# A change to a kernel

A Trainium2 kernel in raw Bass. Each change is traced through the code before it is run; then its result is given, and at the end why.

## The kernel

This version passes the check below. Parts that the changes do not touch are left out, as marked.

~~~python
from contextlib import ExitStack
import concourse.bass as bass
from concourse import mybir
F32 = mybir.dt.float32
F32R = mybir.dt.float32r
BF16 = mybir.dt.bfloat16
I32 = mybir.dt.int32
U32 = mybir.dt.uint32
ALU = mybir.AluOpType
ACT = mybir.ActivationFunctionType
AX = mybir.AxisListType
C = 128
B, N = 8, 256
TOK = B * N
H, D = 16, 8
MLP = 4 * C
G = H // 2
CH = 512
NC = TOK // CH
BC = CH // N
KT = N // 128
WARM = (8, 2)
VW = D + 1
EPS = 1e-6
MASKED = -float(2 ** 100)
ONES_BF16 = 0x3F803F80
Q_PARTS = [0, 0, 0, 1, 1, 2]
K_PARTS = [0, 1, 2, 0, 1, 0]
SLOTS = len(Q_PARTS)
HEAD_ROWS = D * SLOTS
ROW_MASK = 2 * HEAD_ROWS
ROW_MAX = ROW_MASK + 1
HALVES = 2 * B
UNITS = B * G
MT = MLP // C
LEAD = 8
P_LN_SUM, P_INVERSE_SUM, P_OVER_SUM, P_PROJECT, P_SQUARE, P_MEAN, P_LN_NORM, P_INVERSE_NORM, P_NORM, P_SHIFT, \
    P_SECOND_PART = (7, 8, 9, 10, 12, 13, 15, 16, 17, 19, 22)
RING = 3
LAG = 2
AT_INVERSE_SUM, AT_OVER_SUM, AT_PROJECT, AT_RESIDUAL, AT_SQUARE, AT_MEAN, AT_GUARD, AT_INVERSE_NORM, AT_NORM, \
    AT_SHIFT, AT_SECOND_PART = (3, 3, 5, 5, 6, 7, 7, 8, 8, 9, 9)
OUT_LAG = 3
SPLIT_PAIRS = NC * MLP // C - 2
GB = OUT_LAG + 1
V_NORM, V_SCALE_B, V_SHIFT_B, V_PROJ_B, V_B2, V_B1 = 0, 1, 2, 3, 4, 5
NVEC = V_B1 + 2 * MLP // C
def turn_position(k):
    return 4 * k + 4
def project_position(c):
    return BC * G * (c + 1) + LEAD + P_PROJECT
def square_position(c):
    return BC * G * (c + 1) + LEAD + P_MEAN
# ... lines 54 to 62 left out
ITEMS = ring_items()
SLOTS_MLP = list(range(AT_PROJECT + 1)) + ["project"] + list(range(AT_PROJECT + 1, AT_MEAN + 1)) + ["square"] + \
    list(range(AT_MEAN + 1, NC * MT))
def item(*what):
    return ITEMS.index(what)
def build(nc, x_t, small, mask, front_w, back_w, out_t):
    q_rows = nc.dram_tensor("q_rows", [C, SLOTS, TOK], BF16).ap()
    k_rows = nc.dram_tensor("k_rows", [C, SLOTS, TOK], BF16).ap()
    o_rows = nc.dram_tensor("o_rows", [B, H, 32, N], F32).ap()
    ctx = ExitStack()
    with ctx:
        def sb(name, shape, dt=F32):
            return ctx.enter_context(nc.sbuf_tensor(name, shape, dt))
        def sem(name):
            return ctx.enter_context(nc.semaphore(name))
# ... lines 78 to 82 left out
        scale_w, shift_w, qkv_w = front[:, 0:C], front[:, C:2 * C], front[:, 2 * C:5 * C]
# ... lines 84 to 89 left out
        ones_row = sb("ones_row", [1, CH], BF16)
        zero_row = sb("zero_row", [1, C], BF16)
        words = sb("words", [C, 2])
# ... lines 93 to 99 left out
        mask_add = sb("mask_add", [B, N], BF16)
# ... lines 101 to 106 left out
        rest = sb("rest", [C, 2, 2, CH])
        parts = sb("parts", [C, 2, 2, 3, CH], BF16)
        v_all = sb("v_all", [C, B, KT, H, VW])
        neg_max = sb("neg_max", [C, 2, KT, G // 2, 2])
        max_parts = sb("max_parts", [C, 2, KT, 2, G // 2, 2], BF16)
        max_rows = sb("max_rows", [2 * G, 2, N], BF16)
        p_exp = sb("p_exp", [C, 4, 2, KT, N])
        o_sb = sb("o_sb", [C, 2, CH])
# ... lines 115 to 121 left out
        silu = xn
        with ExitStack() as stacks:
            k_stack = stacks.enter_context(nc.sbuf_tensor("k_stack", [C, NC, G, CH], BF16))
            q_stack = stacks.enter_context(nc.sbuf_tensor("q_stack", [C, NC, G, 2, CH], BF16))
        h2_hi = sb("h2_hi", [C, G // 2, CH], F32R)
        h2_lo = sb("h2_lo", [C, G // 2, CH], F32R)
        sb("k_stack_2_and_3", [C, G, CH])
        w_parts = sb("w_parts", [C, G, CH], F32R)
        gated_hi = sb("gated_hi", [C, G // 2, CH], F32R)
        gated_lo = sb("gated_lo", [C, G // 2, CH], F32R)
        sb("q_stack_2_and_3", [C, 2 * G, CH])
        bank = ctx.enter_context(nc.psum_tensor("bank", [C, 8, CH], F32))
        s_in = sem("s_in")
        s_x = [sem(f"s_x{c}") for c in range(NC)]
        s_wa = sem("s_wa")
        s_wb = sem("s_wb")
        s_const = sem("s_const")
        s_fill0 = sem("s_fill0")
        s_fill = sem("s_fill")
        s_words = sem("s_words")
        s_sig = sem("s_sig")
# ... lines 143 to 160 left out
        s_v_out = sem("s_v_out")
        s_split = [sem("s_split_q"), sem("s_split_k")]
        s_last = [sem("s_last_q"), sem("s_last_k")]
        s_qw = [sem(f"s_qw{i}") for i in range(2)]
        s_kw = [sem(f"s_kw{i}") for i in range(2)]
        s_stack = [sem(f"s_stack{c}") for c in range(NC)]
        s_a = sem("s_a")
        s_ad = sem("s_ad")
        s_mp = sem("s_mp")
        s_mr = [sem(f"s_mr{i}") for i in range(2)]
        s_b = sem("s_b")
        s_e = sem("s_e")
# ... lines 173 to 192 left out
        s_w2 = sem("s_w2")
        s_out = sem("s_out")
        s_store = sem("s_store")
        block = ctx.enter_context(nc.Block())
        @block.sync
        def _(sp):
            sp.dma_start(x_sb[:, 0:CH], x_t[:, 0:CH]).then_inc(s_x[0], 16)
            sp.dma_start(small_sb[:, :], small).then_inc(s_in, 16)
            sp.dma_start(mask_sb[:, :], mask).then_inc(s_in, 16)
            sp.dma_start(front[:, :], front_w).then_inc(s_wa, 16)
            for c in range(1, NC):
                sp.dma_start(x_sb[:, c * CH:(c + 1) * CH], x_t[:, c * CH:(c + 1) * CH]).then_inc(s_x[c], 16)
            sp.dma_start(back[:, :], back_w).then_inc(s_wb, 16)
            for c in range(NC):
                tok = slice(c * CH, (c + 1) * CH)
                if c == 0:
                    sp.wait_ge(s_const, 7)
                    sp.wait_ge(s_mask, 5)
                sp.wait_ge(*((s_fill0, 3), (s_fill, 2 * c))[c >= 1])
                for i in range(BC):
                    b = BC * c + i
                    sp.dma_start(k_stack[ROW_MASK:ROW_MASK + 1, c, :, i * N:(i + 1) * N],
                                 mask_add[b:b + 1, :].unsqueeze(1).to_broadcast([1, G, N])).then_inc(s_stack[c], 16)
                sp.dma_start(q_stack[ROW_MASK:ROW_MASK + 1, c, :, :, :].rearrange("p g r t -> p (g r) t"),
                             ones_row[:, :].unsqueeze(1).to_broadcast([1, 2 * G, CH])).then_inc(s_stack[c], 16)
                for j in range(3):
                    sp.wait_ge(*((s_part0[0], BC * (c + 1)), (s_split[0], c + 1), (s_last[0], c + 1))[j])
                    n, first = 3 - j, Q_PARTS.index(j)
                    sp.dma_start(q_rows[:, first:first + n, tok],
                                 parts[:, c % 2, 0, j:j + 1, :].to_broadcast([C, n, CH])).then_inc(s_qw[c % 2], 16)
                    sp.wait_ge((s_part0, s_split, s_last)[j][1], c + 1)
                    n, first = j + 1, (5, 3, 0)[j]
                    sp.dma_start(k_rows[:, first:first + n, tok], parts[:, c % 2, 1, 0:n, :]).then_inc(s_kw[c % 2], 16)
                sp.wait_ge(s_qw[c % 2], 48 * (c // 2 + 1))
                for par in range(2):
                    rows = q_rows[:, :, tok].rearrange("(g r d) s t -> r (d s) g t", r=2, d=D)
                    sp.dma_start(q_stack[par * HEAD_ROWS:(par + 1) * HEAD_ROWS, c, :, par, :],
                                 rows[par]).then_inc(s_stack[c], 16)
                sp.wait_ge(s_kw[c % 2], 48 * (c // 2 + 1))
                sp.dma_start(k_stack[0:2 * HEAD_ROWS, c, :, :],
                             k_rows[:, :, tok].rearrange("(g e) s t -> (e s) g t", e=2 * D)).then_inc(s_stack[c], 16)
            for k in range(HALVES):
                b, half = divmod(k, 2)
                sp.wait_ge(s_od, k + 1)
                dst = o_rows[b, 8 * half:8 * half + 8, :, :].rearrange("(q j) r t -> (j r) q t", j=4)
                sp.dma_start(dst, o_sb[:, k % 2, :].rearrange("r (q t) -> r q t", q=2)).then_inc(s_ow[k % 2], 16)
                if half:
                    for i in range(2):
                        sp.wait_ge(s_ow[i], 16 * (b + 1))
                    c, at = divmod(b, BC)
                    sp.dma_start(o_num[:, c, at * N:(at + 1) * N], o_rows[b, :, 0:D, :]).then_inc(s_or[c], 16)
                    sp.dma_start(o_den[:, c, at * N:(at + 1) * N],
                                 o_rows[b, :, D:D + 1, :].to_broadcast([H, D, N])).then_inc(s_or[c], 16)
            for b in range(B):
                c, at = b // BC, (b % BC) * N
                sp.wait_ge(s_out, b + 1)
                sp.dma_start(out_t[:, b * N:(b + 1) * N], out_sb[:, c, at:at + N]).then_inc(s_store, 16)
            sp.wait_ge(s_store, 16 * B)
        @block.gpsimd
        def _(pool):
            nc.gpsimd.memset(mean_w[:, :], 1.0 / C).then_inc(s_const, 1)
            nc.gpsimd.memset(ident[:, :], 0.0).then_inc(s_const, 1)
            nc.gpsimd.memset(eye8[:, :], 0.0).then_inc(s_const, 1)
            pool.wait_ge(s_const, 3)
            nc.gpsimd.affine_select(out=eye8[:, :], in_=eye8[:, :], compare_op=ALU.not_equal, fill=1.0, base=0,
                                    pattern=[[-1, B]], channel_multiplier=1).then_inc(s_const, 1)
            nc.gpsimd.affine_select(out=ident[:, :], in_=ident[:, :], compare_op=ALU.not_equal, fill=1.0, base=0,
                                    pattern=[[-1, C]], channel_multiplier=1).then_inc(s_const, 1)
            nc.gpsimd.memset(ones[:, :], 1.0).then_inc(s_const, 1)
            nc.gpsimd.memset(ones_row[:, :], 1.0).then_inc(s_const, 1)
            nc.gpsimd.memset(zero_row[:, :], 0.0).then_inc(s_const, 1)
            nc.gpsimd.memset(v_all[:, :, :, :, D:VW], 1.0).then_inc(s_const, 1)
            for c in range(1, NC):
                nc.gpsimd.memset(k_stack[:, c, :, :].rearrange("p g t -> p (g t)").bitcast(U32), ONES_BF16)\
                  .then_inc(s_fill, 1)
                nc.gpsimd.memset(q_stack[:, c, :, :, :].rearrange("p g r t -> p (g r t)").bitcast(U32), 0)\
                  .then_inc(s_fill, 1)
            def third_parts(c):
                for i in range(2):
                    if c >= 2:
                        pool.wait_ge((s_qw, s_kw)[i][c % 2], 48 * (c // 2))
                    pool.wait_ge(s_split[i], c + 1)
                    nc.gpsimd.tensor_tensor(parts[:, c % 2, i, 2, :], rest[:, c % 2, i, :], parts[:, c % 2, i, 1, :],
                                            ALU.subtract).then_inc(s_last[i], 1)
            third_parts(1)
            third_parts(2)
            for k in range(HALVES):
                pool.wait_ge(s_ad, item("scores", 4 * k + 3, 1) + 1)
                if k >= 2:
                    pool.wait_ge(s_a, item("turn", k - 2) + 1)
                neg = neg_max[:, k % 2, :, :, :]
                nc.gpsimd.tensor_copy(max_parts[:, k % 2, :, 0, :, :], neg).then_inc(s_mp, 1)
                pool.wait_ge(s_mp, 2 * k + 1)
                nc.gpsimd.tensor_tensor(max_parts[:, k % 2, :, 1, :, :], neg, max_parts[:, k % 2, :, 0, :, :],
                                        ALU.subtract).then_inc(s_mp, 1)
                pool.wait_ge(s_ad, item("turn", k) + 1)
                c, at = divmod(k // 2, BC)
                q0 = 4 * (k % 2)
                pool.dma_start(q_stack[ROW_MAX:ROW_MAX + 2, c, q0:q0 + 4, :, at * N:(at + 1) * N]
                               .rearrange("j g r t -> j (g r) t"), max_rows[:, k % 2, :]).then_inc(s_mr[k % 2], 16)
                if k == 0:
                    third_parts(3)
                if 6 <= k < 12:
                    i, second = divmod(k - 6, 2)
                    w = w_mlp[:, i * CH:(i + 1) * CH]
                    if k == 6:
                        pool.wait_ge(s_wb, 16)
                    if second:
                        pool.wait_ge(s_w_parts, 2 * i + 1)
                        nc.gpsimd.tensor_tensor(w_parts[:, 3 + i, :], w, w_parts[:, i, :].bitcast(F32),
                                                ALU.subtract).then_inc(s_w_parts, 1)
                    else:
                        nc.gpsimd.tensor_copy(w_parts[:, i, :], w).then_inc(s_w_parts, 1)
            for n in range(SPLIT_PAIRS):
                pool.wait_ge(s_gated_hi, n + 1)
                if n >= GB:
                    pool.wait_ge(s_w2, n - GB + 1)
                nc.gpsimd.tensor_tensor(gated_lo[:, n % GB, :], gated[:, n % GB, :], gated_hi[:, n % GB, :].bitcast(F32),
                                        ALU.subtract).then_inc(s_gated_lo, 1)
        @block.tensor
        def _(pe):
            def scale_and_shift():
                pe.wait_ge(s_wa, 16)
                pe.wait_ge(s_cond, 3)
                nc.tensor.matmul(bank[:, 0, 0:B], scale_w, cond[:, :], start=True, stop=True)
                nc.tensor.matmul(bank[:, 1, 0:B], shift_w, cond[:, :], start=True, stop=True).then_inc(s_small, 1)
            def flags_by_channel():
                pe.wait_ge(s_const, 6)
                pe.wait_ge(s_mask, 3)
                nc.tensor.matmul(bank[:, 2, 0:B], ones[:, :], any_diag[:, :], start=True, stop=True).then_inc(s_small, 1)
            def keep_clock(n):
                for _ in range(n):
                    nc.tensor.matmul(bank[:, 7, 0:C], mean_w[:, :], mean_w[:, :], start=True, stop=True)
            def mean_square(c):
# ... lines 327 to 329 left out
                nc.tensor.matmul(bank[:, 3 + c % 2, :], mean_w[:, :], sq[:, c % 2, :],
                                 start=True, stop=True).then_inc(s_ss, 1)
            def q_and_k(c):
                pe.wait_ge(s_h, BC * (c + 1))
                for i in range(2):
                    if c >= 1:
                        pe.wait_ge(s_rest[i], (BC, 1)[i] * c)
                    nc.tensor.matmul(bank[:, 5 + i, :], qkv_w[:, i * C:(i + 1) * C], h[:, c % 2, :],
                                     start=True, stop=True).then_inc(s_qk, 1)
            def values(c):
                if c >= 1:
                    pe.wait_ge(s_v_out, c)
                for t in range(CH // C):
                    mm = nc.tensor.matmul(bank[:, 7, t * C:(t + 1) * C], h[:, c % 2, t * C:(t + 1) * C],
                                          qkv_w[:, 2 * C:3 * C], start=True, stop=True)
                mm.then_inc(s_v, 1)
            def ring_bank(n):
                if n >= RING:
                    pe.wait_ge(s_ad, n - RING + 1)
                return bank[:, n % RING, :]
            def query_scores(u, par):
                b, g = divmod(u, G)
                c, at = b // BC, (b % BC) * N
                if u % (BC * G) == 0 and par == 0:
                    pe.wait_ge(s_stack[c], 16 * 6)
                scores = ring_bank(item("scores", u, par))
                for t in range(KT):
                    mm = nc.tensor.matmul(scores[:, t * N:(t + 1) * N],
                                          q_stack[:, c, g, par, at + t * 128:at + (t + 1) * 128],
                                          k_stack[:, c, g, at:at + N], start=True, stop=True)
                mm.then_inc(s_a, 1)
            def turn_maxima(k):
                turned = ring_bank(item("turn", k))
                pe.wait_ge(s_mp, 2 * (k + 1))
                for t in range(KT):
                    mm = nc.tensor.transpose(turned[0:2 * G, t * 64:(t + 1) * 64].bitcast(BF16),
                                             max_parts[:, k % 2, t, :, :, :].rearrange("p j g r -> p (j g r)"),
                                             ident[:, :])
                mm.then_inc(s_a, 1)
            def project(c):
                projected = ring_bank(item("project", c))
                if c == 0:
                    pe.wait_ge(s_wb, 16)
                pe.wait_ge(s_on, c + 1)
                nc.tensor.matmul(projected, proj_w, o_num[:, c, :], start=True, stop=True).then_inc(s_a, 1)
            def mean_square_2(c):
                squares = ring_bank(item("square", c))
                pe.wait_ge(s_sq2, c + 1)
                nc.tensor.matmul(squares, mean_w[:, :], sq2[:, c % 2, :], start=True, stop=True).then_inc(s_a, 1)
            def zero_outputs():
                pe.wait_ge(s_const, 8)
                pe.wait_ge(s_rest[1], NC)
                pe.wait_ge(s_v_out, NC)
                for i in range(2):
                    nc.tensor.matmul(bank[:, 6 + i, :], zero_row[:, :], ones_row[:, :], start=True, stop=True)
            def key_scores(u, par):
                b, g = divmod(u, G)
                c, at = b // BC, (b % BC) * N
                v = 2 * u + par
                if v % 8 == 0:
                    k = u // 4
                    pe.wait_ge(s_mr[k % 2], 16 * (k // 2 + 1))
                if v >= RING:
                    pe.wait_ge(s_e, v - RING + 1)
                for t in range(KT):
                    mm = nc.tensor.matmul(bank[:, RING + v % RING, t * N:(t + 1) * N],
                                          k_stack[:, c, g, at + t * 128:at + (t + 1) * 128],
                                          q_stack[:, c, g, par, at:at + N], start=True, stop=True)
                mm.then_inc(s_b, 1)
            def p_times_v(q, t):
                b, g = divmod(2 * q, G)
                k = q // 2
                if t == 0:
                    pe.wait_ge(s_e, 4 * q + 4)
                    if q == 0:
                        pe.wait_ge(s_const, 9)
                    if q % 2 == 0 and k >= 2:
                        pe.wait_ge(s_od, k - 1)
                for j in range(4):
                    mm = nc.tensor.matmul(bank[32 * j:32 * j + VW, 6 + k % 2, (q % 2) * N:(q % 2 + 1) * N],
                                          v_all[:, b, t, 2 * g + j, :],
                                          p_exp[:, (2 * q + j // 2) % 4, j % 2, t, :],
                                          start=(t == 0), stop=(t == KT - 1), tile_position=(0, 32 * j))
                if t == KT - 1:
                    mm.then_inc(s_pv, 1)
            def slot_banks(what):
                j = SLOTS_MLP.index(what)
# ... lines 417 to 425 left out
            def project_last():
                out = slot_banks("project")[0]
                pe.wait_ge(s_on, NC)
                nc.tensor.matmul(out, proj_w, o_num[:, NC - 1, :], start=True, stop=True).then_inc(s_proj, 1)
            def mean_square_last():
                out = slot_banks("square")[0]
                pe.wait_ge(s_sq2, NC)
                nc.tensor.matmul(out, mean_w[:, :], sq2[:, (NC - 1) % 2, :], start=True, stop=True).then_inc(s_ss2, 1)
# ... lines 434 to 448 left out
            def mlp_out(n):
# ... lines 450 to 463 left out
                pe.wait_ge(s_gated_lo, n + 1)
                nc.tensor.matmul(out, w_hi, gated_lo[:, n % GB, :], start=False, stop=(m == MT - 1)).then_inc(s_w2, 1)
            pe.wait_ge(s_const, 1)
            keep_clock(WARM[0])
# ... lines 468 to 481 left out
            for p in range(UNITS + LEAD):
                u = p - LEAD
                if p < UNITS:
                    query_scores(p, 0)
                if u >= 0:
                    key_scores(u, 0)
                if p < UNITS:
                    query_scores(p, 1)
                if u >= 0:
                    key_scores(u, 1)
                if p == 2:
                    values(3)
                if u == 0:
# ... lines 495 to 517 left out
        def _(act):
            nc.scalar.preload_act_table_set("natural_log_exp_and_others")
            def square(c):
                act.wait_ge(s_x[c], 16)
                if c >= 2:
                    act.wait_ge(s_ss, c - 1)
                nc.scalar.activation(sq[:, c % 2, :], x_sb[:, c * CH:(c + 1) * CH], ACT.Square).then_inc(s_sq, 1)
            def logarithm(t, s):
                nc.scalar.activation(t, t, ACT.Ln).then_inc(s, 1)
            def power_of_logarithm(t, exponent, s, n):
                act.wait_ge(s, n)
                nc.scalar.activation(t, t, ACT.Exp, scale=exponent).then_inc(s, 1)
            def inverse_norm(c):
                act.wait_ge(s_rs, c + 1)
                logarithm(rs[:, c, :], s_inv)
                power_of_logarithm(rs[:, c, :], -0.5, s_inv, 2 * c + 1)
            def shifted(c):
                for b in range(BC * c, BC * c + BC):
                    at = (b % BC) * N
                    act.wait_ge(s_xn, b + 1)
                    if c >= 2:
                        act.wait_ge(s_v, c - 1)
                    nc.scalar.activation(h[:, c % 2, at:at + N], xn[:, c % 2, at:at + N], ACT.Identity,
                                         bias=shift[:, b:b + 1]).then_inc(s_h, 1)
            def first_parts(c):
                if c >= 2:
                    act.wait_ge(s_qw[c % 2], 48 * (c // 2))
                    act.wait_ge(s_kw[c % 2], 48 * (c // 2))
                act.wait_ge(s_qk, 2 * c + 1)
                for i in range(BC):
                    nc.scalar.activation(parts[:, c % 2, 0, 0, i * N:(i + 1) * N], bank[:, 5, i * N:(i + 1) * N],
                                         ACT.Copy, scale=any_all[:, BC * c + i:BC * c + i + 1]).then_inc(s_part0[0], 1)
                act.wait_ge(s_qk, 2 * c + 2)
                nc.scalar.activation(parts[:, c % 2, 1, 0, :], bank[:, 6, :], ACT.Copy).then_inc(s_part0[1], 1)
            def values(c):
                act.wait_ge(s_v, c + 1)
                nc.scalar.activation(v_all[:, BC * c:BC * (c + 1), :, :, 0:D],
                                     bank[:, 7, :].rearrange("p (b t h d) -> p b t h d", b=BC, t=KT, h=H),
                                     ACT.Copy).then_inc(s_v_out, 1)
            square(0)
            act.wait_ge(s_in, 32)
            nc.scalar.activation(sig[:, :], c_sb, ACT.Exp, scale=-1.0).then_inc(s_sig, 1)
            square(1)
            inverse_norm(0)
            square(2)
            act.wait_ge(s_shift, 1)
            shifted(0)
            inverse_norm(1)
            act.wait_ge(s_any, 1)
            first_parts(0)
            shifted(1)
# ... lines 569 to 580 left out
            def drain_output(k):
                act.wait_ge(s_pv, 2 * k + 2)
                if k >= 2:
                    act.wait_ge(s_ow[k % 2], 16 * (k // 2))
                nc.scalar.activation(o_sb[:, k % 2, :], bank[:, 6 + k % 2, :], ACT.Copy).then_inc(s_od, 1)
            def ln_sum(c):
                act.wait_ge(s_or[c], 32 * BC)
                logarithm(o_den[:, c, :], s_rec)
            def inverse_sum(c):
                power_of_logarithm(o_den[:, c, :], -1.0, s_rec, 2 * c + 1)
# ... lines 591 to 595 left out
            def ln_norm_2(c):
                act.wait_ge(*((s_ad, item("square", c) + 1) if c < NC - 1 else (s_rs3, 1)))
                logarithm(rs2[:, c, :], s_inv2)
            def inverse_norm_2(c):
                power_of_logarithm(rs2[:, c, :], -0.5, s_inv2, 2 * c + 1)
# ... lines 601 to 662 left out
        def _(dve):
            nc.vector.memset(words[:, 0:1].bitcast(U32), ONES_BF16).then_inc(s_words, 1)
            nc.vector.memset(words[:, 1:2], 0.0).then_inc(s_words, 1)
            dve.wait_ge(s_words, 2)
            def words_of(rows):
                return rows.bitcast(F32).rearrange("p (s t) -> p s t", t=CH)
            word = words[:, 0:1].unsqueeze(2).to_broadcast([C, 4, CH])
            nc.vector.tensor_copy(words_of(k_stack[:, 0, :, :].rearrange("p g t -> p (g t)")), word).then_inc(s_fill0, 1)
            word = words[:, 1:2].unsqueeze(2).to_broadcast([C, 4, CH])
            for i in range(2):
                half_stack = q_stack[:, 0, i * G // 2:(i + 1) * G // 2, :, :].rearrange("p g r t -> p (g r t)")
                nc.vector.tensor_copy(words_of(half_stack), word).then_inc(s_fill0, 1)
            dve.wait_ge(s_in, 32)
            dve.wait_ge(s_sig, 1)
            nc.vector.tensor_scalar(sig[:, :], sig[:, :], 1.0, None, ALU.add).then_inc(s_cond, 1)
# ... lines 678 to 680 left out
            nc.vector.tensor_tensor(cond[:, :], c_sb, sig[:, :], ALU.mult).then_inc(s_cond, 1)
            def flags():
                nc.vector.tensor_scalar(valid[:, :], mask_sb[:, :], 0.0, None, ALU.not_equal).then_inc(s_mask, 1)
                dve.wait_ge(s_mask, 1)
                nc.vector.tensor_reduce(out=any_valid[:, :], in_=valid[:, :], axis=AX.X, op=ALU.max).then_inc(s_mask, 1)
                dve.wait_ge(s_mask, 2)
                dve.wait_ge(s_const, 5)
                nc.vector.tensor_scalar(any_diag[:, :], eye8[:, :], any_valid[:, :], None, ALU.mult).then_inc(s_mask, 1)
            def gains():
                dve.wait_ge(s_small, 1)
                nc.vector.tensor_scalar(gain[:, :], bank[:, 0, 0:B], vec[:, V_SCALE_B:V_SCALE_B + 1], 1.0,
                                        ALU.add, ALU.add).then_inc(s_gain, 1)
                nc.vector.tensor_scalar(shift[:, :], bank[:, 1, 0:B], vec[:, V_SHIFT_B:V_SHIFT_B + 1], None,
                                        ALU.add).then_inc(s_shift, 1)
                dve.wait_ge(s_gain, 1)
                nc.vector.tensor_scalar(gain[:, :], gain[:, :], 0.1, 10.0, ALU.max, ALU.min).then_inc(s_gain, 1)
                dve.wait_ge(s_gain, 2)
                nc.vector.tensor_scalar(gain[:, :], gain[:, :], vec[:, V_NORM:V_NORM + 1], None,
                                        ALU.mult).then_inc(s_gain, 1)
            def added_to_masked():
                nc.vector.tensor_scalar(valid[:, :], valid[:, :], 1.0, -MASKED, ALU.subtract, ALU.mult).then_inc(s_mask, 1)
                dve.wait_ge(s_mask, 4)
                nc.vector.tensor_scalar(mask_add[:, :], valid[:, :], any_valid[:, :], None, ALU.mult).then_inc(s_mask, 1)
            def guard(c):
                dve.wait_ge(s_ss, c + 1)
                nc.vector.tensor_scalar(rs[:, c, :], bank[:, 3 + c % 2, :], EPS * EPS, None,
                                        ALU.max).then_inc(s_rs, 1)
            def norm(c):
                if c == 0:
                    dve.wait_ge(s_gain, 3)
                dve.wait_ge(s_inv, 2 * c + 2)
                for i in range(BC):
                    b = BC * c + i
                    if c >= 2:
                        dve.wait_ge(s_h, b - 3)
                    nc.vector.scalar_tensor_tensor(out=xn[:, c % 2, i * N:(i + 1) * N],
                                                   in0=x_sb[:, b * N:(b + 1) * N], scalar=gain[:, b:b + 1],
                                                   in1=rs[:, c, i * N:(i + 1) * N],
                                                   op0=ALU.mult, op1=ALU.mult).then_inc(s_xn, 1)
            def split(c):
                q_part, k_part, rest_q, rest_k = parts[:, c % 2, 0, :, :], parts[:, c % 2, 1, :, :], *(
                    rest[:, c % 2, i, :] for i in range(2))
                if c >= 2:
                    for s in s_last:
                        dve.wait_ge(s, c - 1)
                dve.wait_ge(s_part0[0], BC * (c + 1))
                for i in range(BC):
                    at = slice(i * N, (i + 1) * N)
                    nc.vector.scalar_tensor_tensor(out=rest_q[:, at], in0=bank[:, 5, at],
                                                   scalar=any_all[:, BC * c + i:BC * c + i + 1], in1=q_part[:, 0, at],
                                                   op0=ALU.mult, op1=ALU.subtract).then_inc(s_rest[0], 1)
                dve.wait_ge(s_part0[1], c + 1)
                nc.vector.tensor_tensor(rest_k, bank[:, 6, :], k_part[:, 0, :], ALU.subtract).then_inc(s_rest[1], 1)
                dve.wait_ge(s_rest[0], BC * (c + 1))
                nc.vector.tensor_copy(q_part[:, 1, :], rest_q).then_inc(s_split[0], 1)
                dve.wait_ge(s_rest[1], c + 1)
                nc.vector.tensor_copy(k_part[:, 1, :], rest_k).then_inc(s_split[1], 1)
                if c == 0:
                    dve.wait_ge(s_split[0], 1)
                    nc.vector.tensor_tensor(q_part[:, 2, :], rest_q, q_part[:, 1, :], ALU.subtract).then_inc(s_last[0], 1)
                    dve.wait_ge(s_split[1], 1)
                    nc.vector.tensor_tensor(k_part[:, 2, :], rest_k, k_part[:, 1, :], ALU.subtract).then_inc(s_last[1], 1)
            def maxima(u):
                k, g = divmod(u, 4)
                if g == 0 and k >= 2:
                    dve.wait_ge(s_mp, 2 * (k - 1))
                for par in range(2):
                    n = item("scores", u, par)
                    dve.wait_ge(s_a, n + 1)
                    nc.vector.tensor_reduce(out=neg_max[:, k % 2, :, g, par],
                                            in_=bank[:, n % RING, :].rearrange("p (t k) -> p t k", t=KT),
                                            axis=AX.X, op=ALU.max, negate=True).then_inc(s_ad, 1)
            def turned(k):
                n = item("turn", k)
                dve.wait_ge(s_a, n + 1)
                if k >= 2:
                    dve.wait_ge(s_mr[k % 2], 16 * (k // 2))
                nc.vector.tensor_copy(max_rows[:, k % 2, :],
                                      bank[0:2 * G, n % RING, 0:2 * 64].bitcast(BF16)).then_inc(s_ad, 1)
            def drain_output(k):
                dve.wait_ge(s_pv, 2 * k + 2)
                dve.wait_ge(s_od, k)
                dve.wait_ge(s_ow[k % 2], 16 * (k // 2))
                nc.vector.tensor_copy(o_sb[:, k % 2, :], bank[:, 6 + k % 2, :]).then_inc(s_od, 1)
            def over_sum(c):
                dve.wait_ge(s_rec, 2 * c + 2)
                nc.vector.tensor_tensor(o_num[:, c, :], o_num[:, c, :], o_den[:, c, :], ALU.mult).then_inc(s_on, 1)
            def residual(c, at, done):
                nc.vector.scalar_tensor_tensor(out=y[:, c, :], in0=bank[:, at, :],
                                               scalar=vec[:, V_PROJ_B:V_PROJ_B + 1],
                                               in1=x_sb[:, c * CH:(c + 1) * CH], op0=ALU.add,
                                               op1=ALU.add).then_inc(done, 1)
            def guard_2(c, at, done):
                nc.vector.tensor_scalar(rs2[:, c, :], bank[:, at, :], EPS * EPS, None, ALU.max).then_inc(done, 1)
            def norm_2(c):
                dve.wait_ge(s_inv2, 2 * c + 2)
# ... lines 777 to 793 left out
                    nc.vector.scalar_tensor_tensor(out=out_sb[:, c, at:at + N], in0=bank[:, 6 + c % 2, at:at + N],
                                                   scalar=vec[:, V_B2:V_B2 + 1], in1=y[:, c, at:at + N],
                                                   op0=ALU.add, op1=ALU.add).then_inc(s_out, 1)
            guard(0)
            gains()
            flags()
            norm(0)
            guard(1)
            dve.wait_ge(s_small, 2)
            nc.vector.tensor_copy(any_all[:, :], bank[:, 2, 0:B]).then_inc(s_any, 1)
            guard(2)
            norm(1)
            added_to_masked()
            split(0)
            norm(2)
            guard(3)
            split(1)
# ... lines 811 to 873 left out
def kernel(x, cond_1024, mask_BxS_ik0, L0_cond_norm_w, L0_cond_scale_w, L0_cond_scale_b, L0_cond_shift_w,
# ... lines 875 to 878 left out
    from concourse.bass_utils import run_bass_kernel_spmd
    def turned(a):
        return np.ascontiguousarray(np.asarray(a).T)
    vectors = [np.asarray(v).reshape(-1, C) for v in
               (L0_cond_norm_w, L0_cond_scale_b, L0_cond_shift_b, L0_cond_proj_b, L0_cond_mlp_b2, L0_cond_mlp_b1,
                cond_1024)]
    w2 = np.asarray(L0_cond_mlp_w2).T.reshape(MT, C, C).transpose(1, 0, 2).reshape(C, MLP)
    arrays = {
        "x_t": turned(np.asarray(x).reshape(TOK, C)),
        "small": turned(np.concatenate(vectors, axis=0)),
        "mask": np.ascontiguousarray(mask_BxS_ik0),
        "front_w": turned(np.concatenate([L0_cond_scale_w, L0_cond_shift_w, L0_cond_qkv_w], axis=0)),
        "back_w": np.concatenate([turned(L0_cond_proj_w), turned(L0_cond_mlp_w1), w2], axis=1),
    }
    nc = bacc.Bacc("TRN2", target_bir_lowering=False, num_devices=1)
    args = [nc.dram_tensor(name, a.shape, mybir.dt.from_np(a.dtype), kind="ExternalInput").ap()
            for name, a in arrays.items()]
    out_t = nc.dram_tensor("out_t", (C, TOK), F32, kind="ExternalOutput").ap()
# ... lines 897 to 900 left out
~~~

## The check

Each version is built for the chip and then run in the instruction-level simulator with its race detector on. The run must end, and the outputs must be finite and agree with the reference within bounds. A version can fail by a data race, a semaphore race, a deadlock, NaN or inf, wrong values, a read of memory that it has not written, or a refusal by the build. The simulator fills memory that was never written with NaN and refuses most reads of bytes that still belong to an earlier tile. The race detector takes semaphore waits and drains, with what follows from them, as order. Queue order serves between TensorE's matmuls and transposes, except in the row-tile case below; on another engine it does not order a compute instruction's write after an earlier compute instruction's read, whatever the distance. It also counts as data races, when nothing orders them, two engines on one PSUM bank and 32-partition quadrant, reads included; two matmuls from different row tiles of one tiling mode into one bank and quadrant; and two Pool instructions in which different Q7 cores both read or both write the same 16 partitions, the cores being counted from each operand's start partition. A wait on an engine's compute instruction covers its earlier compute instructions. Most reads of SBUF or PSUM bytes last written under another tensor's name are refused, padding included.

## Change 1, to the kernel above

~~~diff
--- before.py
+++ after.py
@@ -27,9 +27,11 @@
 Q_PARTS = [0, 0, 0, 1, 1, 2]
 K_PARTS = [0, 1, 2, 0, 1, 0]
 SLOTS = len(Q_PARTS)
-HEAD_ROWS = D * SLOTS
-ROW_MASK = 2 * HEAD_ROWS
-ROW_MAX = ROW_MASK + 1
+PITCH = 8
+HEAD_ROWS = D * PITCH
+ROW_MASK = 55
+ROW_MAX = 62
+STACK_DMAS = 2 * SLOTS + BC + 1
 HALVES = 2 * B
 UNITS = B * G
 MT = MLP // C
@@ -66,8 +68,6 @@
 def item(*what):
     return ITEMS.index(what)
 def build(nc, x_t, small, mask, front_w, back_w, out_t):
-    q_rows = nc.dram_tensor("q_rows", [C, SLOTS, TOK], BF16).ap()
-    k_rows = nc.dram_tensor("k_rows", [C, SLOTS, TOK], BF16).ap()
     o_rows = nc.dram_tensor("o_rows", [B, H, 32, N], F32).ap()
     ctx = ExitStack()
     with ctx:
@@ -107,8 +107,8 @@
         rest = sb("rest", [C, 2, 2, CH])
         parts = sb("parts", [C, 2, 2, 3, CH], BF16)
         v_all = sb("v_all", [C, B, KT, H, VW])
-        neg_max = sb("neg_max", [C, 2, KT, G // 2, 2])
-        max_parts = sb("max_parts", [C, 2, KT, 2, G // 2, 2], BF16)
+        neg_max = sb("neg_max", [C, 2, KT, 2, G // 2])
+        max_parts = sb("max_parts", [C, 2, KT, 2, 2, G // 2], BF16)
         max_rows = sb("max_rows", [2 * G, 2, N], BF16)
         p_exp = sb("p_exp", [C, 4, 2, KT, N])
         o_sb = sb("o_sb", [C, 2, CH])
@@ -122,21 +122,20 @@
         silu = xn
         with ExitStack() as stacks:
             k_stack = stacks.enter_context(nc.sbuf_tensor("k_stack", [C, NC, G, CH], BF16))
-            q_stack = stacks.enter_context(nc.sbuf_tensor("q_stack", [C, NC, G, 2, CH], BF16))
+            q_stack = stacks.enter_context(nc.sbuf_tensor("q_stack", [C, NC, G, CH], BF16))
         h2_hi = sb("h2_hi", [C, G // 2, CH], F32R)
         h2_lo = sb("h2_lo", [C, G // 2, CH], F32R)
-        sb("k_stack_2_and_3", [C, G, CH])
-        w_parts = sb("w_parts", [C, G, CH], F32R)
         gated_hi = sb("gated_hi", [C, G // 2, CH], F32R)
         gated_lo = sb("gated_lo", [C, G // 2, CH], F32R)
-        sb("q_stack_2_and_3", [C, 2 * G, CH])
+        w_parts = sb("w_parts", [C, G, CH], F32R)
         bank = ctx.enter_context(nc.psum_tensor("bank", [C, 8, CH], F32))
         s_in = sem("s_in")
         s_x = [sem(f"s_x{c}") for c in range(NC)]
         s_wa = sem("s_wa")
         s_wb = sem("s_wb")
         s_const = sem("s_const")
-        s_fill0 = sem("s_fill0")
+        s_fill_k = sem("s_fill_k")
+        s_fill_q = [sem(f"s_fill_q{c}") for c in range(2)]
         s_fill = sem("s_fill")
         s_words = sem("s_words")
         s_sig = sem("s_sig")
@@ -161,8 +160,6 @@
         s_v_out = sem("s_v_out")
         s_split = [sem("s_split_q"), sem("s_split_k")]
         s_last = [sem("s_last_q"), sem("s_last_k")]
-        s_qw = [sem(f"s_qw{i}") for i in range(2)]
-        s_kw = [sem(f"s_kw{i}") for i in range(2)]
         s_stack = [sem(f"s_stack{c}") for c in range(NC)]
         s_a = sem("s_a")
         s_ad = sem("s_ad")
@@ -193,6 +190,8 @@
         s_w2 = sem("s_w2")
         s_out = sem("s_out")
         s_store = sem("s_store")
+        def words_of(rows):
+            return rows.bitcast(F32).rearrange("p (s t) -> p s t", t=CH)
         block = ctx.enter_context(nc.Block())
         @block.sync
         def _(sp):
@@ -204,33 +203,33 @@
                 sp.dma_start(x_sb[:, c * CH:(c + 1) * CH], x_t[:, c * CH:(c + 1) * CH]).then_inc(s_x[c], 16)
             sp.dma_start(back[:, :], back_w).then_inc(s_wb, 16)
             for c in range(NC):
-                tok = slice(c * CH, (c + 1) * CH)
                 if c == 0:
                     sp.wait_ge(s_const, 7)
+                if c <= 1:
+                    sp.wait_ge(s_fill_q[c], 1)
+                else:
+                    sp.wait_ge(s_fill, 2 * c - 2)
+                sp.dma_start(q_stack[ROW_MASK:C:HEAD_ROWS, c, :, :],
+                             ones_row[:, :].unsqueeze(1).to_broadcast([1, 2 * G, CH])).then_inc(s_stack[c], 16)
+                if c == 0:
                     sp.wait_ge(s_mask, 5)
-                sp.wait_ge(*((s_fill0, 3), (s_fill, 2 * c))[c >= 1])
+                if c <= 1:
+                    sp.wait_ge(s_fill_k, c + 1)
                 for i in range(BC):
                     b = BC * c + i
-                    sp.dma_start(k_stack[ROW_MASK:ROW_MASK + 1, c, :, i * N:(i + 1) * N],
-                                 mask_add[b:b + 1, :].unsqueeze(1).to_broadcast([1, G, N])).then_inc(s_stack[c], 16)
-                sp.dma_start(q_stack[ROW_MASK:ROW_MASK + 1, c, :, :, :].rearrange("p g r t -> p (g r) t"),
-                             ones_row[:, :].unsqueeze(1).to_broadcast([1, 2 * G, CH])).then_inc(s_stack[c], 16)
+                    sp.dma_start(k_stack[ROW_MASK:C:HEAD_ROWS, c, :, i * N:(i + 1) * N],
+                                 mask_add[b:b + 1, :].unsqueeze(1).to_broadcast([1, 2 * G, N])).then_inc(s_stack[c], 16)
                 for j in range(3):
                     sp.wait_ge(*((s_part0[0], BC * (c + 1)), (s_split[0], c + 1), (s_last[0], c + 1))[j])
-                    n, first = 3 - j, Q_PARTS.index(j)
-                    sp.dma_start(q_rows[:, first:first + n, tok],
-                                 parts[:, c % 2, 0, j:j + 1, :].to_broadcast([C, n, CH])).then_inc(s_qw[c % 2], 16)
+                    for slot in range(SLOTS):
+                        if Q_PARTS[slot] == j:
+                            sp.dma_start(q_stack[slot:C:PITCH, c, :, :],
+                                         parts[:, c % 2, 0, j, :]).then_inc(s_stack[c], 16)
                     sp.wait_ge((s_part0, s_split, s_last)[j][1], c + 1)
-                    n, first = j + 1, (5, 3, 0)[j]
-                    sp.dma_start(k_rows[:, first:first + n, tok], parts[:, c % 2, 1, 0:n, :]).then_inc(s_kw[c % 2], 16)
-                sp.wait_ge(s_qw[c % 2], 48 * (c // 2 + 1))
-                for par in range(2):
-                    rows = q_rows[:, :, tok].rearrange("(g r d) s t -> r (d s) g t", r=2, d=D)
-                    sp.dma_start(q_stack[par * HEAD_ROWS:(par + 1) * HEAD_ROWS, c, :, par, :],
-                                 rows[par]).then_inc(s_stack[c], 16)
-                sp.wait_ge(s_kw[c % 2], 48 * (c // 2 + 1))
-                sp.dma_start(k_stack[0:2 * HEAD_ROWS, c, :, :],
-                             k_rows[:, :, tok].rearrange("(g e) s t -> (e s) g t", e=2 * D)).then_inc(s_stack[c], 16)
+                    for slot in range(SLOTS):
+                        if K_PARTS[slot] == j:
+                            sp.dma_start(k_stack[slot:C:PITCH, c, :, :],
+                                         parts[:, c % 2, 1, j, :]).then_inc(s_stack[c], 16)
             for k in range(HALVES):
                 b, half = divmod(k, 2)
                 sp.wait_ge(s_od, k + 1)
@@ -262,19 +261,22 @@
             nc.gpsimd.memset(ones_row[:, :], 1.0).then_inc(s_const, 1)
             nc.gpsimd.memset(zero_row[:, :], 0.0).then_inc(s_const, 1)
             nc.gpsimd.memset(v_all[:, :, :, :, D:VW], 1.0).then_inc(s_const, 1)
-            for c in range(1, NC):
+            def fill(c):
                 nc.gpsimd.memset(k_stack[:, c, :, :].rearrange("p g t -> p (g t)").bitcast(U32), ONES_BF16)\
                   .then_inc(s_fill, 1)
-                nc.gpsimd.memset(q_stack[:, c, :, :, :].rearrange("p g r t -> p (g r t)").bitcast(U32), 0)\
+                nc.gpsimd.memset(q_stack[:, c, :, :].rearrange("p g t -> p (g t)").bitcast(U32), 0)\
                   .then_inc(s_fill, 1)
             def third_parts(c):
                 for i in range(2):
                     if c >= 2:
-                        pool.wait_ge((s_qw, s_kw)[i][c % 2], 48 * (c // 2))
+                        pool.wait_ge(s_stack[c - 2], 16 * STACK_DMAS)
                     pool.wait_ge(s_split[i], c + 1)
                     nc.gpsimd.tensor_tensor(parts[:, c % 2, i, 2, :], rest[:, c % 2, i, :], parts[:, c % 2, i, 1, :],
                                             ALU.subtract).then_inc(s_last[i], 1)
+            pool.wait_ge(s_last[1], 1)
+            fill(2)
             third_parts(1)
+            fill(3)
             third_parts(2)
             for k in range(HALVES):
                 pool.wait_ge(s_ad, item("scores", 4 * k + 3, 1) + 1)
@@ -288,8 +290,10 @@
                 pool.wait_ge(s_ad, item("turn", k) + 1)
                 c, at = divmod(k // 2, BC)
                 q0 = 4 * (k % 2)
-                pool.dma_start(q_stack[ROW_MAX:ROW_MAX + 2, c, q0:q0 + 4, :, at * N:(at + 1) * N]
-                               .rearrange("j g r t -> j (g r) t"), max_rows[:, k % 2, :]).then_inc(s_mr[k % 2], 16)
+                for r in range(2):
+                    first = r * HEAD_ROWS + ROW_MAX
+                    pool.dma_start(q_stack[first:first + 2, c, q0:q0 + 4, at * N:(at + 1) * N],
+                                   max_rows[G * r:G * (r + 1), k % 2, :]).then_inc(s_mr[k % 2], 16)
                 if k == 0:
                     third_parts(3)
                 if 6 <= k < 12:
@@ -347,23 +351,27 @@
                 if n >= RING:
                     pe.wait_ge(s_ad, n - RING + 1)
                 return bank[:, n % RING, :]
-            def query_scores(u, par):
+            def query_scores(u):
                 b, g = divmod(u, G)
                 c, at = b // BC, (b % BC) * N
-                if u % (BC * G) == 0 and par == 0:
-                    pe.wait_ge(s_stack[c], 16 * 6)
-                scores = ring_bank(item("scores", u, par))
+                if u % (BC * G) == 0:
+                    pe.wait_ge(s_stack[c], 16 * STACK_DMAS)
+                scores = [ring_bank(item("scores", u, r)) for r in range(2)]
                 for t in range(KT):
-                    mm = nc.tensor.matmul(scores[:, t * N:(t + 1) * N],
-                                          q_stack[:, c, g, par, at + t * 128:at + (t + 1) * 128],
-                                          k_stack[:, c, g, at:at + N], start=True, stop=True)
-                mm.then_inc(s_a, 1)
+                    for r in range(2):
+                        rows = slice(r * HEAD_ROWS, r * HEAD_ROWS + ROW_MAX)
+                        mm = nc.tensor.matmul(scores[r][:, t * N:(t + 1) * N],
+                                              q_stack[rows, c, g, at + t * 128:at + (t + 1) * 128],
+                                              k_stack[rows, c, g, at:at + N], start=True, stop=True,
+                                              tile_position=(r * HEAD_ROWS, 0))
+                        if t == KT - 1:
+                            mm.then_inc(s_a, 1)
             def turn_maxima(k):
                 turned = ring_bank(item("turn", k))
                 pe.wait_ge(s_mp, 2 * (k + 1))
                 for t in range(KT):
                     mm = nc.tensor.transpose(turned[0:2 * G, t * 64:(t + 1) * 64].bitcast(BF16),
-                                             max_parts[:, k % 2, t, :, :, :].rearrange("p j g r -> p (j g r)"),
+                                             max_parts[:, k % 2, t, :, :, :].rearrange("p r j g -> p (r j g)"),
                                              ident[:, :])
                 mm.then_inc(s_a, 1)
             def project(c):
@@ -382,20 +390,24 @@
                 pe.wait_ge(s_v_out, NC)
                 for i in range(2):
                     nc.tensor.matmul(bank[:, 6 + i, :], zero_row[:, :], ones_row[:, :], start=True, stop=True)
-            def key_scores(u, par):
+            def key_scores(u):
                 b, g = divmod(u, G)
                 c, at = b // BC, (b % BC) * N
-                v = 2 * u + par
-                if v % 8 == 0:
+                v = 2 * u
+                if u % 4 == 0:
                     k = u // 4
-                    pe.wait_ge(s_mr[k % 2], 16 * (k // 2 + 1))
-                if v >= RING:
-                    pe.wait_ge(s_e, v - RING + 1)
+                    pe.wait_ge(s_mr[k % 2], 32 * (k // 2 + 1))
+                if v + 1 >= RING:
+                    pe.wait_ge(s_e, v + 1 - RING + 1)
                 for t in range(KT):
-                    mm = nc.tensor.matmul(bank[:, RING + v % RING, t * N:(t + 1) * N],
-                                          k_stack[:, c, g, at + t * 128:at + (t + 1) * 128],
-                                          q_stack[:, c, g, par, at:at + N], start=True, stop=True)
-                mm.then_inc(s_b, 1)
+                    for r in range(2):
+                        rows = slice(r * HEAD_ROWS, (r + 1) * HEAD_ROWS)
+                        mm = nc.tensor.matmul(bank[:, RING + (v + r) % RING, t * N:(t + 1) * N],
+                                              k_stack[rows, c, g, at + t * 128:at + (t + 1) * 128],
+                                              q_stack[rows, c, g, at:at + N], start=True, stop=True,
+                                              tile_position=(r * HEAD_ROWS, 0))
+                        if t == KT - 1:
+                            mm.then_inc(s_b, 1)
             def p_times_v(q, t):
                 b, g = divmod(2 * q, G)
                 k = q // 2
@@ -482,13 +494,9 @@
             for p in range(UNITS + LEAD):
                 u = p - LEAD
                 if p < UNITS:
-                    query_scores(p, 0)
+                    query_scores(p)
                 if u >= 0:
-                    key_scores(u, 0)
-                if p < UNITS:
-                    query_scores(p, 1)
-                if u >= 0:
-                    key_scores(u, 1)
+                    key_scores(u)
                 if p == 2:
                     values(3)
                 if u == 0:
@@ -541,8 +549,7 @@
                                          bias=shift[:, b:b + 1]).then_inc(s_h, 1)
             def first_parts(c):
                 if c >= 2:
-                    act.wait_ge(s_qw[c % 2], 48 * (c // 2))
-                    act.wait_ge(s_kw[c % 2], 48 * (c // 2))
+                    act.wait_ge(s_stack[c - 2], 16 * STACK_DMAS)
                 act.wait_ge(s_qk, 2 * c + 1)
                 for i in range(BC):
                     nc.scalar.activation(parts[:, c % 2, 0, 0, i * N:(i + 1) * N], bank[:, 5, i * N:(i + 1) * N],
@@ -554,6 +561,11 @@
                 nc.scalar.activation(v_all[:, BC * c:BC * (c + 1), :, :, 0:D],
                                      bank[:, 7, :].rearrange("p (b t h d) -> p b t h d", b=BC, t=KT, h=H),
                                      ACT.Copy).then_inc(s_v_out, 1)
+            def fill_q1():
+                act.wait_ge(s_words, 2)
+                nc.scalar.activation(words_of(q_stack[:, 1, :, :].rearrange("p g t -> p (g t)")),
+                                     words[:, 1:2].unsqueeze(2).to_broadcast([C, 4, CH]), ACT.Copy).then_inc(s_fill_q[1], 1)
+            fill_q1()
             square(0)
             act.wait_ge(s_in, 32)
             nc.scalar.activation(sig[:, :], c_sb, ACT.Exp, scale=-1.0).then_inc(s_sig, 1)
@@ -664,14 +676,12 @@
             nc.vector.memset(words[:, 0:1].bitcast(U32), ONES_BF16).then_inc(s_words, 1)
             nc.vector.memset(words[:, 1:2], 0.0).then_inc(s_words, 1)
             dve.wait_ge(s_words, 2)
-            def words_of(rows):
-                return rows.bitcast(F32).rearrange("p (s t) -> p s t", t=CH)
-            word = words[:, 0:1].unsqueeze(2).to_broadcast([C, 4, CH])
-            nc.vector.tensor_copy(words_of(k_stack[:, 0, :, :].rearrange("p g t -> p (g t)")), word).then_inc(s_fill0, 1)
-            word = words[:, 1:2].unsqueeze(2).to_broadcast([C, 4, CH])
-            for i in range(2):
-                half_stack = q_stack[:, 0, i * G // 2:(i + 1) * G // 2, :, :].rearrange("p g r t -> p (g r t)")
-                nc.vector.tensor_copy(words_of(half_stack), word).then_inc(s_fill0, 1)
+            for c in range(2):
+                nc.vector.tensor_copy(words_of(k_stack[:, c, :, :].rearrange("p g t -> p (g t)")),
+                                      words[:, 0:1].unsqueeze(2).to_broadcast([C, 4, CH])).then_inc(s_fill_k, 1)
+                if c == 0:
+                    nc.vector.tensor_copy(words_of(q_stack[:, c, :, :].rearrange("p g t -> p (g t)")),
+                                          words[:, 1:2].unsqueeze(2).to_broadcast([C, 4, CH])).then_inc(s_fill_q[0], 1)
             dve.wait_ge(s_in, 32)
             dve.wait_ge(s_sig, 1)
             nc.vector.tensor_scalar(sig[:, :], sig[:, :], 1.0, None, ALU.add).then_inc(s_cond, 1)
@@ -747,14 +757,14 @@
                 for par in range(2):
                     n = item("scores", u, par)
                     dve.wait_ge(s_a, n + 1)
-                    nc.vector.tensor_reduce(out=neg_max[:, k % 2, :, g, par],
+                    nc.vector.tensor_reduce(out=neg_max[:, k % 2, :, par, g],
                                             in_=bank[:, n % RING, :].rearrange("p (t k) -> p t k", t=KT),
                                             axis=AX.X, op=ALU.max, negate=True).then_inc(s_ad, 1)
             def turned(k):
                 n = item("turn", k)
                 dve.wait_ge(s_a, n + 1)
                 if k >= 2:
-                    dve.wait_ge(s_mr[k % 2], 16 * (k // 2))
+                    dve.wait_ge(s_mr[k % 2], 32 * (k // 2))
                 nc.vector.tensor_copy(max_rows[:, k % 2, :],
                                       bank[0:2 * G, n % RING, 0:2 * 64].bitcast(BF16)).then_inc(s_ad, 1)
             def drain_output(k):
@@ -794,17 +804,17 @@
                     nc.vector.scalar_tensor_tensor(out=out_sb[:, c, at:at + N], in0=bank[:, 6 + c % 2, at:at + N],
                                                    scalar=vec[:, V_B2:V_B2 + 1], in1=y[:, c, at:at + N],
                                                    op0=ALU.add, op1=ALU.add).then_inc(s_out, 1)
+            flags()
+            added_to_masked()
             guard(0)
             gains()
-            flags()
             norm(0)
             guard(1)
             dve.wait_ge(s_small, 2)
             nc.vector.tensor_copy(any_all[:, :], bank[:, 2, 0:B]).then_inc(s_any, 1)
             guard(2)
+            split(0)
             norm(1)
-            added_to_masked()
-            split(0)
             norm(2)
             guard(3)
             split(1)
@@ -879,6 +889,8 @@
     from concourse.bass_utils import run_bass_kernel_spmd
     def turned(a):
         return np.ascontiguousarray(np.asarray(a).T)
+    by_row = [(2 * g + r) * D + d for r in range(2) for d in range(D) for g in range(G)]
+    qkv_w = np.asarray(L0_cond_qkv_w)
     vectors = [np.asarray(v).reshape(-1, C) for v in
                (L0_cond_norm_w, L0_cond_scale_b, L0_cond_shift_b, L0_cond_proj_b, L0_cond_mlp_b2, L0_cond_mlp_b1,
                 cond_1024)]
@@ -887,7 +899,8 @@
         "x_t": turned(np.asarray(x).reshape(TOK, C)),
         "small": turned(np.concatenate(vectors, axis=0)),
         "mask": np.ascontiguousarray(mask_BxS_ik0),
-        "front_w": turned(np.concatenate([L0_cond_scale_w, L0_cond_shift_w, L0_cond_qkv_w], axis=0)),
+        "front_w": turned(np.concatenate([L0_cond_scale_w, L0_cond_shift_w, qkv_w[0:C][by_row], qkv_w[C:2 * C][by_row],
+                                         qkv_w[2 * C:3 * C]], axis=0)),
         "back_w": np.concatenate([turned(L0_cond_proj_w), turned(L0_cond_mlp_w1), w2], axis=1),
     }
     nc = bacc.Bacc("TRN2", target_bir_lowering=False, num_devices=1)
~~~

### Trace

1. The hunks, in order.
   - Constants: `PITCH = 8`, `HEAD_ROWS` 64, `ROW_MASK` 55, `ROW_MAX` 62, `STACK_DMAS` 15.
   - `q_rows` and `k_rows` leave DRAM.
   - `neg_max` becomes [C,2,KT,2,4]; `max_parts` becomes [C,2,KT,2,2,4].
   - `q_stack` loses its parity axis; `w_parts` and the `gated` tensors move.
   - `s_fill0`, `s_qw`, `s_kw` go; `s_fill_k`, `s_fill_q` come.
   - SP writes stack rows straight from `parts`.
   - Pool keeps fills 2 and 3, with new waits, and issues two maxima DMAs per `k`.
   - PE score matmuls become two row tiles; the transpose view is renamed.
   - ACT gains `fill_q1`; DVE fills k 0, k 1 and q 0, writes maxima as `par, g`, and reorders its start.
   - Host rows of Q and K are permuted by `by_row`.

2. Does the direct DMA put channels on the right rows? `q_stack[slot:C:PITCH, c, :, :]` names 16 partitions, [16,8,512]; its source is [128,512], the same 65536 elements. Channel `(r*8+d)*8+g` goes to partition `slot+8*(8r+d)`, group `g`, and `by_row` gives that order. For r=1, d=0, slot 0 the partition is 64. The partition step is in dim 0, as SBUF operands need. Unequal shapes of equal size already occur in the old `max_rows` DMA, [2,8,256] from [16,256].

3. Spare rows: each pitch has slots 6 and 7. Row 55 is slot 7 of d=6, and rows 62 and 63 are slots 6 and 7 of d=7; adding 64 gives the same for r=1. K holds ones there and Q zeros, so unused products vanish. The ones DMA writes partitions 55 and 119, 2*8*512 elements from 1*16*512. The mask DMA moves 2*8*256 elements from 1*16*256.

4. Counts on `s_stack[c]`: 1 ones, 2 masks, 6 Q, 6 K = 15, and every wait is for 240, the full sum. Fills: c=0 and 1 use `s_fill_q[c]` and `s_fill_k >= c+1`; c=2 waits `s_fill >= 2` and c=3 `s_fill >= 4`, which Pool's fill(2) and fill(3) supply. Fill(2) waits `s_last[1] >= 1`, from DVE's split(0), which needs no Pool fill.

5. Reuse of `parts`: ACT's `first_parts(2)` and Pool's `third_parts(2)` wait `s_stack[0] >= 240`, past every DMA that read parity 0. DVE's split(2) waits `s_part0`, raised by ACT after that same wait. The removed `s_qw`/`s_kw` waits are therefore replaced.

6. Overlays: `k_stack` and `q_stack` are 32768 bytes each. Four tensors of 8192 (`h2_hi`, `h2_lo`, `gated_hi`, `gated_lo`) cover K chunks 0 to 3; `w_parts`, 16384, covers Q chunks 0 and 1. Pool writes entry 0 at k=6 and entry 3 at k=7, both in chunk 0. Turn 6 is placed at p=28, with u=20, beyond units 0 to 15. Entry 4 (chunk 1) is written at k=9, placed at p=40, u=32, beyond unit 31. The `gated` writers are partly left out; the printed PE order gives no conflict.

7. Row tiles: `query_scores` puts r=0 and r=1 in successive ring banks if their items are adjacent (`ring_items` is left out). Each `ring_bank` waits for the DVE read three items back, so a bank changes row tile only after a semaphore. `key_scores` with v=2u waits `s_e >= v-1`, covering exp of v-3 and v-2, the last users of both banks. For v=2 the wait is 1 and the banks are 5 and 3; bank 3 last held v=0. Per the Trainium skill's TensorE page, matmuls complete in program order, so `s_a` and `s_b` count as before. The 62-row query operands leave rows 62 and 63 out, so the Pool's DMA there does not meet them.

8. Does the wait on `s_mr` match? Two DMAs of 16 per `k`: k=0 gives 32, k=2 gives 64; `turned(2)` waits 32 before rewriting `max_rows`. The counts agree, with no mixing between k and k+2.

9. Do the maxima reach their own rows? DVE writes `neg_max[:, k % 2, :, par, g]`. Pool's unchanged lines write `max_parts[:, k % 2, :, 0, :, :]` (high part) and `max_parts[:, k % 2, :, 1, :, :]` (low part). So after `t` the axes are part, parity, g. The transpose reads `max_parts[:, k % 2, t, :, :, :].rearrange("p r j g -> p (r j g)")`, which only names the axes and flattens in place. Row index is therefore part*8 + par*4 + g.

10. The DMAs take `max_rows[G * r:G * (r + 1), k % 2, :]`. For r=0, rows 0 to 3 (high, parity 0) go to partition 62 and rows 4 to 7 (high, parity 1) to partition 63. For r=1, rows 8 to 11 (low, parity 0) go to 126 and 12 to 15 (low, parity 1) to 127. The intended pair for r=0 is high and low of parity 0. This happens for every k, from 0 to 15.

11. Effect: even heads get score - m0' - m1', and odd heads get only two small low parts, hence almost no subtraction. Is that harmless, since softmax ignores a shift constant over keys? Exactly so while exp stays in range: numerator and ones column shift alike. With fp32, odd heads overflow once the scaled maximum passes about 88. Even heads underflow entirely when the other head's maximum is as large, making the sum 0 and `ACT.Ln` of it infinite. Input sizes are not printed (`kernel` is partly left out). Three-part Q and K, a gain clamp reaching 10, and a low part of the maximum, pointless unless the bf16 rounding error of the maximum matters in the exponent, all point to scores far above 88.

12. Startup order: `flags()` and `added_to_masked()` come first. They need `s_in` (already awaited) and `s_const >= 5`, and `valid` is rewritten after `s_mask >= 2` closed the reduce. split(0) before norm(1) needs ACT's `first_parts(0)`, which needs guard(1) and `s_any`, both earlier. `fill_q1` waits `s_words >= 2`, and its copy of zeros is legal SBUF to SBUF.

13. Weighing: orders, counts and overlays close as printed; the axis mismatch in steps 9 and 10 is certain on every schedule. Its visible form depends on score size. Large scores should give inf from odd heads' exp, or infinities from zero sums in even heads. Moderate scores would leave the result nearly unchanged, and wrong finite values lie in a narrow band between. The forecast is inf or NaN from the attention exponentials.

Verdict before the run: it produces NaN or inf (chance of passing: 14 in 100).

### Result

The version produced NaN or inf.

~~~text
NonfiniteError: dt.float32@bank_set+2048:[[4096, 128], [1, 512]]_acted has 330 nonfinite elements, 0.5035400390625%
~~~

## Trying a fix

Steps 9 to 11 found this. Offset 2048 in rows of 4096 is bank 4, the key-score bank of v = 1, and 330 of 65536 exponentials are nonfinite. Pool must write the part index after the parity axis, matching `p r j g` and both DMAs without a strided transpose operand.

~~~diff
--- before.py
+++ after.py
@@ -284,7 +284,7 @@
                     pool.wait_ge(s_a, item("turn", k - 2) + 1)
                 neg = neg_max[:, k % 2, :, :, :]
-                nc.gpsimd.tensor_copy(max_parts[:, k % 2, :, 0, :, :], neg).then_inc(s_mp, 1)
+                nc.gpsimd.tensor_copy(max_parts[:, k % 2, :, :, 0, :], neg).then_inc(s_mp, 1)
                 pool.wait_ge(s_mp, 2 * k + 1)
-                nc.gpsimd.tensor_tensor(max_parts[:, k % 2, :, 1, :, :], neg, max_parts[:, k % 2, :, 0, :, :],
+                nc.gpsimd.tensor_tensor(max_parts[:, k % 2, :, :, 1, :], neg, max_parts[:, k % 2, :, :, 0, :],
                                         ALU.subtract).then_inc(s_mp, 1)
                 pool.wait_ge(s_ad, item("turn", k) + 1)
~~~

Turned rows become r*8 + j*4 + g, so rows 0 to 7 carry both parts for parity 0 and rows 8 to 15 for parity 1, as the two DMAs expect. Shapes stay [C, 2, 2, 4], and no count or space total changes. The remaining risk is a later fault that the early stop hid, such as the moved `gated` overlays, whose writers are partly left out. The printed orders make that unlikely. Chance of passing: 87 in 100.

The patched version passed the check.

The pass confirms the axis order and, with it, the row split between the two DMAs; the patched version was not run on a chip. The patch cures the fault and gives up nothing: no wait, count or DMA changes. Keeping the part first in `max_parts` and reading it in the order r, j, g in `turn_maxima` is no ready alternative: those axes do not merge into one step, and that form was not run. The two edited lines were tested only together.

## Why change 1 failed

The rule comes from the code: `rearrange("p r j g -> p (r j g)")` names axes by position, so each writer's index positions must agree with the reader's flattening. Before the change, writer and reader both had the part first, and one DMA spread all 16 rows as `j (g r)`, so the order agreed. A chip would compute the same wrong rows, so it is harmed too; not run.

The trace in hindsight. The forecast was right. Steps 9 and 10 hold and decided it. Step 11 rested on a guess about score size, since `kernel` and the exp lines are partly left out. The result makes its odd-head branch likely, without proving it: the nonfinite values are reported on an activation of bank 4, not at `ACT.Ln` of a zero sum, and bank 4 serves every v with `v % RING` equal to 1, such as 1 and 4, so heads of both parities; the message does not name v. Whether even heads would also have reached a zero sum is not run. Step 7 assumed adjacent `ring_items`, which stay unseen, and step 6 left the `gated` writers open; the patched version changes neither, so the check accepts both there. No second fault showed.

To carry over. When a change swaps axes of a buffer whose axes have equal size (here part and parity, both 2), check each writer's index positions against the reader's flattening, because a `rearrange` that only renames axes moves nothing and no shape check objects.
